# Attention stage: the causal mask on the diagonal key-by-query score blocks moves from the Tensor engine to the Vector engine

A Trainium2 kernel in raw Bass, reviewed for correctness before it was run.

## The reference

~~~python
import numpy as np
import jax
import jax.numpy as jnp
def _softmax(x, axis=-1):
    return jax.nn.softmax(x, axis=axis)
def _gelu(x):
    return jax.nn.gelu(x, approximate=True)
def _silu(x):
    return jax.nn.silu(x)
def _sigmoid(x):
    return jax.nn.sigmoid(x)
def _layernorm(x, axis=-1, eps=1e-05):
    m = jnp.mean(x, axis=axis, keepdims=True)
    v = jnp.var(x, axis=axis, keepdims=True)
    return (x - m) / jnp.sqrt(v + eps)
def _scatter_add(tgt, idx, src, axis=0):
    return tgt.at[idx].add(src)
def _segment_sum(src, seg, n):
    return jax.ops.segment_sum(src, seg, n)
kernel_name = 'mk_prb_d2_jaxref_r4_2d12f4'
def setup_inputs(seed: int=0):
    np.random.seed(seed)
    _w = jnp.asarray
    def _L0_attn_setup():
        import jax, jax.numpy as jnp
        import numpy as np
        HIDDEN = 512
        NUM_HEADS = 16
        HEAD_SIZE = HIDDEN // NUM_HEADS
        SEQ = 512
        BATCH = 2
        def alibi_causal_bias(seq_len: int, num_heads: int) -> jnp.ndarray:
            i = jnp.arange(seq_len)[:, None]
            j = jnp.arange(seq_len)[None, :]
            dist = -(i - j).astype(jnp.float32)
            causal = jnp.where(j > i, -jnp.inf, 0.0)
            base = jnp.where(j > i, 0.0, dist) + causal
            if num_heads <= 8:
                slopes = jnp.asarray([1.0 / 2 ** k for k in range(num_heads)], jnp.float32)
            else:
                slopes = jnp.asarray([1.0 / 2 ** (k / 2) for k in range(num_heads)], jnp.float32)
            return slopes[None, :, None, None] * dist[None, None] * (j <= i)[None, None] + causal[None, None]
        key = jax.random.key(seed)
        ks = jax.random.split(key, 3)
        sd = 1.0 / np.sqrt(HIDDEN)
        return {'x': jax.random.normal(ks[0], (BATCH, SEQ, HIDDEN), jnp.float32), 'Wqkv': jax.random.normal(ks[1], (HIDDEN, 3 * HIDDEN), jnp.float32) * sd, 'bqkv': jnp.zeros((3 * HIDDEN,), jnp.float32), 'Wo': jax.random.normal(ks[2], (HIDDEN, HIDDEN), jnp.float32) * sd, 'bo': jnp.zeros((HIDDEN,), jnp.float32)}
    _L0_attn_in = _L0_attn_setup()
    def _L0_ffn_setup():
        import jax, jax.numpy as jnp
        import numpy as np
        H = 512
        key = jax.random.key(seed)
        ks = jax.random.split(key, 10)
        s = 1.0 / np.sqrt(H)
        x = jax.random.normal(ks[0], (4, 512, H), dtype=jnp.float32)
        Wg = jax.random.uniform(ks[1], (2, H), jnp.float32, -s, s)
        W0a = jax.random.uniform(ks[2], (2 * H, H), jnp.float32, -s, s)
        b0a = jax.random.uniform(ks[3], (2 * H,), jnp.float32, -s, s)
        W0b = jax.random.uniform(ks[4], (H, 2 * H), jnp.float32, -s, s)
        b0b = jax.random.uniform(ks[5], (H,), jnp.float32, -s, s)
        W1a = jax.random.uniform(ks[6], (2 * H, H), jnp.float32, -s, s)
        b1a = jax.random.uniform(ks[7], (2 * H,), jnp.float32, -s, s)
        W1b = jax.random.uniform(ks[8], (H, 2 * H), jnp.float32, -s, s)
        b1b = jax.random.uniform(ks[9], (H,), jnp.float32, -s, s)
        return {'x': x, 'Wg': Wg, 'W0a': W0a, 'b0a': b0a, 'W0b': W0b, 'b0b': b0b, 'W1a': W1a, 'b1a': b1a, 'W1b': W1b, 'b1b': b1b}
    _L0_ffn_in = _L0_ffn_setup()
    def _L1_attn_setup():
        import jax, jax.numpy as jnp
        import numpy as np
        EPS = 1e-05
        CHUNK = 128
        def lightning_attn(q, k, v, ld, chunk=CHUNK):
            b, n, h, d = q.shape
            nc = n // chunk
            idx = jnp.arange(chunk)
            diff = idx[:, None] - idx[None, :]
            mask = diff >= 0
            D = jnp.exp(ld[:, None, None] * jnp.where(mask, diff, 0)) * mask
            q_decay = jnp.exp(ld[None, :] * (idx + 1)[:, None])
            k_decay = jnp.exp(ld[None, :] * (chunk - 1 - idx)[:, None])
            chunk_decay = jnp.exp(ld * chunk)
            qc = jnp.moveaxis(q.reshape(b, nc, chunk, h, d), 1, 0)
            kc = jnp.moveaxis(k.reshape(b, nc, chunk, h, d), 1, 0)
            vc = jnp.moveaxis(v.reshape(b, nc, chunk, h, d), 1, 0)
            def step(S, inp):
                qb, kb, vb = inp
                scores = jnp.einsum('bchd,bshd->bhcs', qb, kb) * D[None]
                o_intra = jnp.einsum('bhcs,bshd->bchd', scores, vb)
                o_inter = jnp.einsum('bchd,bhde->bche', qb, S) * q_decay[None, :, :, None]
                S_new = chunk_decay[None, :, None, None] * S + jnp.einsum('bshd,bshe->bhde', kb * k_decay[None, :, :, None], vb)
                return (S_new, o_intra + o_inter)
            S0 = jnp.zeros((b, h, d, d), dtype=q.dtype)
            S_final, oc = jax.lax.scan(step, S0, (qc, kc, vc))
            out = jnp.moveaxis(oc, 0, 1).reshape(b, n, h, d)
            return (out, S_final)
        def group_rmsnorm_fused_gate(o, gate, w, num_heads):
            b, n, d = o.shape
            hd = d // num_heads
            o = o * jax.nn.sigmoid(gate)
            og = o.reshape(b, n, num_heads, hd)
            og = og * jax.lax.rsqrt(jnp.mean(og * og, axis=-1, keepdims=True) + EPS)
            return og.reshape(b, n, d) * w
        key = jax.random.key(seed)
        ks = jax.random.split(key, 10)
        B, N, D, H = (2, 1024, 512, 16)
        HD = D // H
        s = 1.0 / np.sqrt(D)
        x = jax.random.normal(ks[0], (B, N, D), dtype=jnp.float32)
        log_decay = -jax.random.uniform(ks[1], (H,), dtype=jnp.float32, minval=0.01, maxval=1.0)
        Wq = jax.random.normal(ks[2], (D, D), dtype=jnp.float32) * s
        Wk = jax.random.normal(ks[3], (D, D), dtype=jnp.float32) * s
        Wv = jax.random.normal(ks[4], (D, D), dtype=jnp.float32) * s
        Wo = jax.random.normal(ks[5], (D, D), dtype=jnp.float32) * s
        Wg1 = jax.random.normal(ks[6], (D, HD), dtype=jnp.float32) * s
        Wg2 = jax.random.normal(ks[7], (HD, D), dtype=jnp.float32) / np.sqrt(HD)
        norm_w = jnp.ones((D,), dtype=jnp.float32)
        return {'x': x, 'log_decay': log_decay, 'Wq': Wq, 'Wk': Wk, 'Wv': Wv, 'Wo': Wo, 'Wg1': Wg1, 'Wg2': Wg2, 'norm_w': norm_w}
    _L1_attn_in = _L1_attn_setup()
    def _L1_ffn_setup():
        import jax, jax.numpy as jnp
        import numpy as np
        EPS = 1e-08
        def _quantize(w):
            gamma = jnp.mean(jnp.abs(w))
            return jnp.clip(jnp.round(w / (gamma + EPS)), -1.0, 1.0)
        def _bitlinear(x, w):
            return jnp.matmul(x, _quantize(w).T)
        key = jax.random.key(seed)
        k1, k2, k3, k4 = jax.random.split(key, 4)
        d, h = (512, 1408)
        x = jax.random.normal(k1, (4, 512, d), dtype=jnp.float32)
        w1 = jax.random.normal(k2, (h, d), dtype=jnp.float32)
        w2 = jax.random.normal(k3, (h, d), dtype=jnp.float32)
        w3 = jax.random.normal(k4, (d, h), dtype=jnp.float32)
        return {'x': x, 'w1': w1, 'w2': w2, 'w3': w3}
    _L1_ffn_in = _L1_ffn_setup()
    _d = {'L0_attn_x': _L0_attn_in['x'], 'L0_attn_Wqkv': _L0_attn_in['Wqkv'], 'L0_attn_bqkv': _L0_attn_in['bqkv'], 'L0_attn_Wo': _L0_attn_in['Wo'], 'L0_attn_bo': _L0_attn_in['bo'], 'L0_ffn_Wg': _L0_ffn_in['Wg'], 'L0_ffn_W0a': _L0_ffn_in['W0a'], 'L0_ffn_b0a': _L0_ffn_in['b0a'], 'L0_ffn_W0b': _L0_ffn_in['W0b'], 'L0_ffn_b0b': _L0_ffn_in['b0b'], 'L0_ffn_W1a': _L0_ffn_in['W1a'], 'L0_ffn_b1a': _L0_ffn_in['b1a'], 'L0_ffn_W1b': _L0_ffn_in['W1b'], 'L0_ffn_b1b': _L0_ffn_in['b1b'], 'L1_attn_log_decay': _L1_attn_in['log_decay'], 'L1_attn_Wq': _L1_attn_in['Wq'], 'L1_attn_Wk': _L1_attn_in['Wk'], 'L1_attn_Wv': _L1_attn_in['Wv'], 'L1_attn_Wo': _L1_attn_in['Wo'], 'L1_attn_Wg1': _L1_attn_in['Wg1'], 'L1_attn_Wg2': _L1_attn_in['Wg2'], 'L1_attn_norm_w': _L1_attn_in['norm_w'], 'L1_ffn_w1': _L1_ffn_in['w1'], 'L1_ffn_w2': _L1_ffn_in['w2'], 'L1_ffn_w3': _L1_ffn_in['w3']}
    _x0 = _d['L0_attn_x']
    _d['L0_attn_x'] = jax.random.normal(jax.random.fold_in(jax.random.key(seed), 1), (1, 2048, 512), dtype=_x0.dtype)
    del _x0
    return _d
def reference(L0_attn_x, L0_attn_Wqkv, L0_attn_bqkv, L0_attn_Wo, L0_attn_bo, L0_ffn_Wg, L0_ffn_W0a, L0_ffn_b0a, L0_ffn_W0b, L0_ffn_b0b, L0_ffn_W1a, L0_ffn_b1a, L0_ffn_W1b, L0_ffn_b1b, L1_attn_log_decay, L1_attn_Wq, L1_attn_Wk, L1_attn_Wv, L1_attn_Wo, L1_attn_Wg1, L1_attn_Wg2, L1_attn_norm_w, L1_ffn_w1, L1_ffn_w2, L1_ffn_w3):
    def _L0_attn_ref(x, Wqkv, bqkv, Wo, bo):
        import jax, jax.numpy as jnp
        import numpy as np
        HIDDEN = 512
        NUM_HEADS = 16
        HEAD_SIZE = HIDDEN // NUM_HEADS
        SEQ = 512
        BATCH = 2
        def alibi_causal_bias(seq_len: int, num_heads: int) -> jnp.ndarray:
            i = jnp.arange(seq_len)[:, None]
            j = jnp.arange(seq_len)[None, :]
            dist = -(i - j).astype(jnp.float32)
            causal = jnp.where(j > i, -jnp.inf, 0.0)
            base = jnp.where(j > i, 0.0, dist) + causal
            if num_heads <= 8:
                slopes = jnp.asarray([1.0 / 2 ** k for k in range(num_heads)], jnp.float32)
            else:
                slopes = jnp.asarray([1.0 / 2 ** (k / 2) for k in range(num_heads)], jnp.float32)
            return slopes[None, :, None, None] * dist[None, None] * (j <= i)[None, None] + causal[None, None]
        b, s, h = x.shape
        scale = 1.0 / np.sqrt(HEAD_SIZE)
        qkv = x @ Wqkv + bqkv
        q, k, v = jnp.split(qkv, 3, axis=-1)
        def heads(t):
            return t.reshape(b, s, NUM_HEADS, HEAD_SIZE).transpose(0, 2, 1, 3)
        q, k, v = (heads(q), heads(k), heads(v))
        scores = jnp.einsum('bhid,bhjd->bhij', q, k) * scale
        scores = scores + alibi_causal_bias(s, NUM_HEADS)
        attn = jax.nn.softmax(scores, axis=-1)
        out = jnp.einsum('bhij,bhjd->bhid', attn, v)
        out = out.transpose(0, 2, 1, 3).reshape(b, s, NUM_HEADS * HEAD_SIZE)
        return out @ Wo + bo
    def _L0_ffn_ref(x, Wg, W0a, b0a, W0b, b0b, W1a, b1a, W1b, b1b):
        import jax, jax.numpy as jnp
        import numpy as np
        H = 512
        scores = jax.nn.softmax(jnp.einsum('bsh,eh->bse', x, Wg), axis=-1)
        top_expert = jnp.argmax(scores, axis=-1)
        h0 = jax.nn.gelu(jnp.einsum('bsh,fh->bsf', x, W0a) + b0a, approximate=False)
        out0 = jnp.einsum('bsf,hf->bsh', h0, W0b) + b0b
        h1 = jax.nn.relu(jnp.einsum('bsh,fh->bsf', x, W1a) + b1a)
        out1 = jnp.einsum('bsf,hf->bsh', h1, W1b) + b1b
        mask0 = (top_expert == 0).astype(x.dtype)[..., None]
        return out0 * mask0 + out1 * (1.0 - mask0)
    def _L1_attn_ref(x, log_decay, Wq, Wk, Wv, Wo, Wg1, Wg2, norm_w):
        import jax, jax.numpy as jnp
        import numpy as np
        EPS = 1e-05
        CHUNK = 128
        def lightning_attn(q, k, v, ld, chunk=CHUNK):
            b, n, h, d = q.shape
            nc = n // chunk
            idx = jnp.arange(chunk)
            diff = idx[:, None] - idx[None, :]
            mask = diff >= 0
            D = jnp.exp(ld[:, None, None] * jnp.where(mask, diff, 0)) * mask
            q_decay = jnp.exp(ld[None, :] * (idx + 1)[:, None])
            k_decay = jnp.exp(ld[None, :] * (chunk - 1 - idx)[:, None])
            chunk_decay = jnp.exp(ld * chunk)
            qc = jnp.moveaxis(q.reshape(b, nc, chunk, h, d), 1, 0)
            kc = jnp.moveaxis(k.reshape(b, nc, chunk, h, d), 1, 0)
            vc = jnp.moveaxis(v.reshape(b, nc, chunk, h, d), 1, 0)
            def step(S, inp):
                qb, kb, vb = inp
                scores = jnp.einsum('bchd,bshd->bhcs', qb, kb) * D[None]
                o_intra = jnp.einsum('bhcs,bshd->bchd', scores, vb)
                o_inter = jnp.einsum('bchd,bhde->bche', qb, S) * q_decay[None, :, :, None]
                S_new = chunk_decay[None, :, None, None] * S + jnp.einsum('bshd,bshe->bhde', kb * k_decay[None, :, :, None], vb)
                return (S_new, o_intra + o_inter)
            S0 = jnp.zeros((b, h, d, d), dtype=q.dtype)
            S_final, oc = jax.lax.scan(step, S0, (qc, kc, vc))
            out = jnp.moveaxis(oc, 0, 1).reshape(b, n, h, d)
            return (out, S_final)
        def group_rmsnorm_fused_gate(o, gate, w, num_heads):
            b, n, d = o.shape
            hd = d // num_heads
            o = o * jax.nn.sigmoid(gate)
            og = o.reshape(b, n, num_heads, hd)
            og = og * jax.lax.rsqrt(jnp.mean(og * og, axis=-1, keepdims=True) + EPS)
            return og.reshape(b, n, d) * w
        b, n, d = x.shape
        H = log_decay.shape[0]
        hd = d // H
        q = jax.nn.silu(jnp.einsum('bnd,de->bne', x, Wq).reshape(b, n, H, hd))
        k = jax.nn.silu(jnp.einsum('bnd,de->bne', x, Wk).reshape(b, n, H, hd))
        v = jax.nn.silu(jnp.einsum('bnd,de->bne', x, Wv).reshape(b, n, H, hd))
        o, _ = lightning_attn(q, k, v, log_decay)
        o = o.reshape(b, n, d)
        gate = jnp.einsum('bnk,kd->bnd', jnp.einsum('bnd,dk->bnk', x, Wg1), Wg2)
        o = group_rmsnorm_fused_gate(o, gate, norm_w, H)
        return jnp.einsum('bnd,de->bne', o, Wo)
    def _L1_ffn_ref(x, w1, w2, w3):
        import jax, jax.numpy as jnp
        import numpy as np
        EPS = 1e-08
        def _quantize(w):
            gamma = jnp.mean(jnp.abs(w))
            return jnp.clip(jnp.round(w / (gamma + EPS)), -1.0, 1.0)
        def _bitlinear(x, w):
            return jnp.matmul(x, _quantize(w).T)
        x1 = _bitlinear(x, w1)
        x2 = _bitlinear(x, w2)
        hidden = jax.nn.sigmoid(x1) * x2
        return _bitlinear(hidden, w3)
    x = L0_attn_x
    xn = _layernorm(x, axis=-1)
    x = x + _L0_attn_ref(xn, L0_attn_Wqkv, L0_attn_bqkv, L0_attn_Wo, L0_attn_bo) + _L0_ffn_ref(xn, L0_ffn_Wg, L0_ffn_W0a, L0_ffn_b0a, L0_ffn_W0b, L0_ffn_b0b, L0_ffn_W1a, L0_ffn_b1a, L0_ffn_W1b, L0_ffn_b1b)
    xn = _layernorm(x, axis=-1)
    x = x + _L1_attn_ref(xn, L1_attn_log_decay, L1_attn_Wq, L1_attn_Wk, L1_attn_Wv, L1_attn_Wo, L1_attn_Wg1, L1_attn_Wg2, L1_attn_norm_w) + _L1_ffn_ref(xn, L1_ffn_w1, L1_ffn_w2, L1_ffn_w3)
    return x
_drawn_inputs = setup_inputs
def setup_inputs(seed=0):
    import zlib
    import numpy as np
    out = dict(_drawn_inputs(seed))
    spreads = {'L0_attn_bqkv': (0.0, 0.1), 'L0_attn_bo': (0.0, 0.1), 'L1_attn_norm_w': (1.0, 0.6)}
    factors = {'L0_ffn_b0a': 3.993,
     'L0_ffn_b1a': 3.256,
     'L1_attn_log_decay': 54.142,
     'L1_attn_Wq': 64.0,
     'L1_attn_Wk': 64.0,
     'L1_attn_Wv': 21.368,
     'L1_attn_Wo': 8.0,
     'L1_attn_Wg1': 22.824,
     'L1_attn_Wg2': 23.052}
    for name, (base, spread) in spreads.items():
        noise = np.random.default_rng([zlib.crc32(name.encode()), seed]).standard_normal(out[name].shape)
        drawn = base * np.exp(spread * noise) if base else spread * noise
        out[name] = jnp.asarray(drawn.astype(out[name].dtype))
    for name, factor in factors.items():
        out[name] = (out[name] * factor).astype(out[name].dtype)
    return out
~~~

## The kernel before

This version passed the check below.

Parts that the change does not touch are left out, as marked.

~~~python
from contextlib import ExitStack
import numpy as np
import concourse.bass as bass
from concourse import mybir
F32 = mybir.dt.float32
F32R = mybir.dt.float32r
BF16 = mybir.dt.bfloat16
U32, I32 = mybir.dt.uint32, mybir.dt.int32
ALU = mybir.AluOpType
ACT = mybir.ActivationFunctionType
AX = mybir.AxisListType
P = 128
T = 2048
D = 512
KT = D // P
CH = 512
NCH = T // CH
NH = 16
HD = D // NH
HPG = P // HD
TT = CH // P
QT = T // P
NT = QT + 1
FH = 1024
FT = FH // P
GH = 1408
GT = GH // P
LN_EPS = 1e-5
NEG = -1e30
class Stage:
# ... lines 31 to 38 left out
    def sb(self, name, shape, dt=F32):
        return self.stack.enter_context(self.nc.sbuf_tensor(f"{self.name}_{name}", shape, dt))
    def ps(self, name, shape):
        return self.stack.enter_context(self.nc.psum_tensor(f"{self.name}_{name}", shape, F32))
    def sem(self, name):
        self.sems.append(self.nc.alloc_semaphore(f"{self.name}_{name}"))
# ... lines 45 to 69 left out
class WeightSplit:
# ... lines 71 to 100 left out
    def wait(self, pe, n=None):
        pe.wait_ge(self.lo_done, len(self.pieces) if n is None else n)
class Quantizer:
    WIDTH = GH // 2
    PIECES = D * GH // P // WIDTH
# ... lines 106 to 114 left out
    def run(self, pool):
# ... lines 116 to 121 left out
        def magnitude(out, x):
            step(pool.tensor_scalar(self.above[:], x, 0.0, 2.0, ALU.max, ALU.mult))
            step(pool.tensor_tensor(out, self.above[:], x, ALU.subtract))
        def add(acc, x):
            step(pool.tensor_tensor(acc, acc, x, ALU.add))
        def fold(buf, n):
# ... lines 128 to 193 left out
class TokenNorm:
    LINKS = 5
    def __init__(self, st, x, xh, xl, ident, turned_out, eps, raw=None):
        self.raw = x if raw is None else raw
        self.x, self.xh, self.xl, self.ident, self.out, self.eps = x, xh, xl, ident, turned_out, eps
# ... lines 199 to 267 left out
LOADS = 4
def normed_qkv_stage(nc, early, w_d, bqk_d, bv_d, x_d, cst_d, wg_d, diff, xn_d, qh_d, ql_d, kh_d, kl_d, v_d, alibi):
    NQK, NP = 2 * KT, 2 * KT + TT
    STATS_AT, ROOT_AT, NORM_AT, GATES_AT, TURN_AT, HIGH_AT, LOW_AT = 0, 1, 2, 4, 5, 6, 7
    with Stage(nc, "qkv") as st:
# ... lines 273 to 301 left out
        def _(sp):
# ... lines 303 to 308 left out
            for t in range(TT):
                sp.dma_start(x[0][:, t, :], rows_of(x_d, 0)[:, t, :]).then_inc(first_in[t], 16)
            sp.dma_start(early.cst[:], cst_d).then_inc(ident_in, 16)
            sp.dma_start(bqk[:], bqk_d).then_inc(b_in, 16)
            sp.dma_start(bv[:], bv_d).then_inc(b_in, 16)
# ... lines 314 to 393 left out
        def _(dve):
            def first_tile(t):
                dve.wait_ge(first_in[t], 16)
            def chunk_in(c):
                return lambda t: dve.wait_ge(x_in[c % 2], ((c + 1) // 2) * 16) if t == 0 else None
            def low(n):
                dve.wait_ge(hi_ready, n + 1)
                dve.tensor_tensor(lo[:, n % 4, :], full[:, n % 4, :], hi[:, n % 4, :].bitcast(F32),
                                  ALU.subtract).then_inc(lo_ready, 1)
            def gates(c):
                for t in range(TT):
# ... lines 405 to 408 left out
                    dve.tensor_tensor_reduce(out=product[:], in0=x[c % 2][:, t, :], in1=wg[:, 0, :], scale=1.0, scalar=0.0,
                                             op0=ALU.mult, op1=ALU.add, accum_out=diff[:, n:n + 1]).then_inc(gated, 1)
            dve.memset(eps[:], LN_EPS).then_inc(eps_set, 1)
            norm.stats(dve, 0, first_tile)
# ... lines 413 to 415 left out
            dve.wait_ge(ident_in, 16)
            for i, t in enumerate((early.ident, early.neg_q, early.neg_k)):
                dve.tensor_copy(t[:], early.cst[:, i, :]).then_inc(bf_ready, 1)
            dve.wait_ge(wg_in, 16)
            dve.tensor_tensor(wg[:, 0, :], wg[:, 0, :], wg[:, 1, :], ALU.subtract).then_inc(wg_ready, 1)
# ... lines 421 to 423 left out
            for c in range(NCH):
                for m in range(NP):
                    dve.wait_ge(made, c * NP + m + 1)
                    if m < NQK:
# ... lines 428 to 430 left out
                        dve.tensor_scalar(full[:, m % 4, :], acc[:, m % 4, :], bqk[:, m:m + 1],
                                          float(HD) ** -0.5 if m < KT else 1.0,
                                          ALU.add, ALU.mult).then_inc(taken, 1)
                        if m:
                            low(n - 1)
                    else:
                        t = m - NQK
                        if t == 0:
                            low(c * NQK + NQK - 1)
                            if c:
                                dve.wait_ge(v_stored, c * 16)
                        dve.tensor_tensor(vb[:, t, :], acc[:, m % 4, :], bv[:], ALU.add).then_inc(taken, 1)
                    if c + 1 < NCH:
                        if m == STATS_AT:
# ... lines 445 to 462 left out
QROWS, SROWS, KROWS = 3 * HD, 3 * HD + 4, 3 * HD + 6
MAIN = [(c, kt) for c in range(NCH) for kt in range(TT * (c + 1))]
UNITS = [(t, g) for t in range(QT) for g in range(t // TT + 1)]
NS = len(MAIN)
NPAIR = NH // 2
CHUNK_END = [sum(TT * (b + 1) for b in range(c + 1)) for c in range(NCH)]
LEAD, FIRST_LEAD = 28, 20
MAX_LAG, STORE_LAG, FETCH_LAG, FETCH_BEFORE = 2, 2, 8, 3
def main_span(c, kt):
    off = max(kt - TT * c, 0) * P
    return off, min(off, CH - 2 * P)
def unit_span(t, g):
    width = CH if g < t // TT else (t % TT + 1) * P
    return width, max(width, 2 * P)
def units_ahead(g):
    return min(FIRST_LEAD + 3 * (g // 2), g + LEAD, NPAIR * NS)
def step_of_unit(v):
    return -1 if v < FIRST_LEAD else next(g for g in range(0, NPAIR * NS, 2) if units_ahead(g + 2) > v)
def first_step_of(n):
    return n // NCH * NS + (CHUNK_END[n % NCH - 1] if n % NCH else 0)
def last_unit_of(n):
    return n // NCH * NS + CHUNK_END[n % NCH] - 1
class Route:
    def __init__(self, st):
        self.diff = st.sb("diff", [P, QT])
        self.idx, self.take = st.sb("idx", [P, NT], U32), st.sb("take", [P, NT], U32)
        self.f0, self.f1, self.expert = st.sb("f0", [P, NT]), st.sb("f1", [P, NT]), st.sb("expert", [P, NT], I32)
class Router:
    PAD, PARTS = 16, 5
    def __init__(self, st, rt, room, cst_d, ids_d, dump_d, idx_d, out):
        self.rt, self.cst_d, self.ids_d, self.dump_d, self.idx_d, self.out = rt, cst_d, ids_d, dump_d, idx_d, out
        cst, work = room
        self.cst = cst[:, 0:2 * P + NT + QT]
        self.tri, self.ones = cst[:, 0:P], cst[:, P:2 * P]
        self.starts, self.token = cst[:, 2 * P:2 * P + NT], cst[:, 2 * P + NT:2 * P + NT + QT]
        n = self.PARTS * (self.PAD + QT)
        self.counts_all = work[:, 0:n]
        self.counts = work[:, 0:n].rearrange("p (a b) -> p a b", a=self.PARTS)
        self.rank, self.place = work[:, n:n + NT], work[:, n + NT:n + NT + QT]
        self.base = work[:, n + 2 * NT:n + 2 * NT + 1]
        self.ids, self.pos = st.sb("ids", [P, QT], U32), st.sb("pos", [P, QT], U32)
        self.cst_in, self.ids_in = st.sem("route_cst_in"), st.sem("route_ids_in")
        self.cleared, self.counted = st.sem("route_cleared"), st.sem("route_counted")
# ... lines 506 to 508 left out
    def load(self, eng):
        eng.dma_start(self.cst, self.cst_d).then_inc(self.cst_in, 16)
        eng.dma_start(self.ids[:], self.ids_d).then_inc(self.ids_in, 16)
    def count(self, dve):
# ... lines 513 to 517 left out
        for i in range(self.PARTS - 1):
            shift = 2 ** i
            chain.link(dve.tensor_tensor(self.counts[:, i + 1, pad:], self.counts[:, i, pad:],
                                         self.counts[:, i, pad - shift:pad + QT - shift], ALU.add))
        assert chain.n == self.PARTS
    def ranks(self, pe):
        pad = self.PAD
        pe.wait_ge(self.cst_in, 16)
        pe.wait_ge(self.counted, self.PARTS)
        pe.matmul(self.out[:, 0:QT], self.tri, self.counts[:, 0, pad:], start=True, stop=False)
        pe.matmul(self.out[:, 0:QT], self.ones, self.counts[:, 4, pad - 1:pad - 1 + QT], start=False, stop=True)
        pe.matmul(self.out[:, QT:NT], self.ones, self.counts[:, 4, pad + QT - 1:pad + QT], start=True, stop=True
                  ).then_inc(self.ranked, 1)
    def places(self, dve):
# ... lines 532 to 534 left out
        dve.wait_ge(self.rank_taken, 1)
        rank = self.rank[:, 0:QT]
        chain = Chain(dve, self.step, 0)
        chain.link(dve.tensor_scalar(rt.f0[:], self.starts, self.rank[:, QT:NT], None, ALU.is_lt))
        chain.link(dve.tensor_scalar(rt.f1[:], rt.f0[:], -1.0, 1.0, ALU.mult, ALU.add))
        chain.link(dve.tensor_copy(rt.expert[:], rt.f1[:]))
        chain.link(dve.tensor_reduce(self.base, rt.f0[:], AX.X, ALU.add))
        chain.link(dve.tensor_scalar(self.base, self.base, float(P), None, ALU.mult))
        chain.link(dve.tensor_tensor(self.place, self.token, rank, ALU.subtract))
        chain.link(dve.tensor_scalar(self.place, self.place, self.base, None, ALU.add))
        chain.link(dve.tensor_tensor(rank, rank, self.place, ALU.subtract))
        chain.link(dve.tensor_scalar(rank, rank, -1.0, None, ALU.add))
        chain.link(dve.tensor_tensor(rank, rank, first, ALU.mult))
        chain.link(dve.tensor_tensor(self.place, self.place, rank, ALU.add))
        dve.tensor_copy(self.pos[:], self.place).then_inc(self.placed, 1)
    def store(self, pool):
        by_place = self.idx_d.rearrange("(j p) a -> p (j a)", p=P)
        pool.wait_ge(self.ids_in, 16)
        pool.dma_start(self.idx_d, self.dump_d).then_inc(self.filled, 16)
        pool.wait_ge(self.filled, 16)
        pool.wait_ge(self.placed, 1)
        for t in range(QT):
            pool.indirect_dma_start(self.idx_d, bass.IndirectOffsetOnAxis(ap=self.pos[:, t:t + 1], axis=0),
                                    self.ids[:, t:t + 1], None).then_inc(self.scattered, 16)
        pool.wait_ge(self.scattered, QT * 16)
        pool.dma_start(self.rt.idx[:], by_place, allow_slow_non_contiguous=True).then_inc(self.idx_in, 16)
        pool.wait_ge(self.idx_in, 16)
def attention_stage(nc, early, aq_d, ak_d, qh_d, ql_d, kh_d, kl_d, v_d, rows_d, att_d, sum_d, rt, route_d, w, ahead, ternary):
    with Stage(nc, "att") as st:
        cst, ident, neg_q, neg_k = early.cst, early.ident, early.neg_q, early.neg_k
        qs, ks = ([Early.operands(t) for t in pair] for pair in ((w.wah, w.wal), (w.wbh, w.wbl)))
        vs = [st.sb(f"vs{i}", [P, QT, 4 * HD]) for i in range(2)]
        probs = st.sb("probs", [P, 4, 2, CH])
        maxes = st.sb("maxes", [P, 2, QT, NCH])
        negmax = st.sb("negmax", [P, 2, TT])
        turned = st.sb("turned", [P, P])
        split = turned[:].rearrange("p (t a h) -> p a h t", t=TT, h=2)[:, 0:2]
        rows = [st.sb(f"rows{i}", [P, TT, HD]) for i in range(2)]
        att = st.sb("att", [P, 2, CH])
        scores = st.ps("scores", [P, 2, 2, CH])
        unit = st.ps("unit", [P, 2, CH])
        outp = st.ps("outp", [P, 2, CH])
        turned_set, ones_set = st.sem("turned_set"), st.sem("ones_set")
        pair_in = [st.sem(f"pair_in{i}") for i in range(2)]
        v_in, row_in, rows_stored = ([st.sem(f"{n}{i}") for i in range(2)] for n in ("v_in", "row_in", "rows_stored"))
        unit_made, unit_taken = st.sem("unit_made"), st.sem("unit_taken")
        max_step, rows_ready = st.sem("max_step"), st.sem("rows_ready")
        scored, exped, summed = st.sem("scored"), st.sem("exped"), st.sem("summed")
        copied, stored = st.sem("copied"), [st.sem(f"stored{i}") for i in range(2)]
        block = st.block()
        MAX_LINKS = 3
        SPLIT_FROM, SPLIT_EVERY = 25, 3
        NG, NN = NPAIR * NS, NPAIR * NCH
        ws = WeightSplit(st, FH, ahead, 2)
        quantizer = Quantizer(st, ternary)
        router = Router(st, rt, quantizer.raw, *route_d, outp[:, 1, :])
        def v_cols(h):
            return slice(h * 2 * HD, (h + 1) * 2 * HD)
        def load_values(eng, p):
            eng.dma_start(vs[p % 2][:, :, HD:3 * HD], v_d[:, p * 2 * HD:(p + 1) * 2 * HD].rearrange(
                "(t p) d -> p t d", p=P)).then_inc(v_in[p % 2], 16)
        @block.sync
        def _(sp):
            def queries(p, t):
                load_queries(sp, qs[p % 2], p, t, qh_d, ql_d, aq_d, pair_in[p % 2])
            def keys(p, t):
                load_keys(sp, ks[p % 2], p, t, kh_d, kl_d, ak_d, pair_in[p % 2])
            first, late, whole = slice(0, T - CH), slice(T - CH, T), slice(0, T)
            def store(p, c):
                n = p * NCH + c
                sp.wait_ge(copied, n + 1)
                for h in range(2):
                    o, s = (HD, 0) if h == 0 else (2 * HD, 3 * HD)
                    sp.dma_start(att_d[(p * 2 + h) * HD:(p * 2 + h + 1) * HD, c * CH:(c + 1) * CH],
                                 att[o:o + HD, c % 2, :]).then_inc(stored[c % 2], 16)
                    sp.dma_start(sum_d[p * 2 + h:p * 2 + h + 1, c * CH:(c + 1) * CH], att[s:s + 1, c % 2, :]
                                 ).then_inc(stored[c % 2], 16)
            queries(1, first)
            queries(1, late)
            keys(1, whole)
            load_values(sp, 1)
            for p in range(NPAIR):
                if p:
                    store(p - 1, NCH - 1)
                    if p + 1 < NPAIR:
                        sp.wait_ge(summed, p * NS)
                        queries(p + 1, late)
                        keys(p + 1, whole)
                        load_values(sp, p + 1)
                store(p, 0)
                store(p, 1)
                if p + 2 < NPAIR:
                    sp.wait_ge(scored, p * NS + NS - QT)
                    queries(p + 2, first)
                store(p, 2)
            store(NPAIR - 1, NCH - 1)
        @block.tensor
        def _(pe):
            def unit_product(v, h):
                p, (t, g) = v // NS, UNITS[v % NS]
                par = p % 2
                width, cover = unit_span(t, g)
                if p and v % NS == 0 and h == 0:
                    pe.wait_ge(pair_in[par], (p + 1) // 2 * 3 * LOADS * 16)
                if v:
                    pe.wait_ge(unit_taken, 2 * v + h - 1)
                diag = g == t // TT
                last = pe.matmul(unit[:, h, 0:cover], qs[par][0:SROWS, h, t * P:(t + 1) * P],
                                 ks[par][0:SROWS, h, g * CH:g * CH + cover], start=True, stop=not diag)
                if diag:
                    last = pe.matmul(unit[:, h, width - P:width], ident[:], neg_q[:], start=False, stop=True)
                last.then_inc(unit_made, 1)
            def score(g):
                p, (c, kt) = g // NS, MAIN[g % NS]
                par, n = p % 2, p * NCH + c
                off, start = main_span(c, kt)
                if kt == 0:
                    pe.wait_ge(row_in[n % 2], (n // 2 + 1) * 16)
                if g % NS == 0:
                    pe.wait_ge(v_in[par], (p // 2 + 1) * 16)
                if g == 0:
                    pe.wait_ge(ones_set, 2)
                if g >= 2:
                    pe.wait_ge(exped, g - 1)
                for h in range(2):
                    diag = kt >= TT * c
                    last = pe.matmul(scores[:, g % 2, h, start:CH], ks[par][:, h, kt * P:(kt + 1) * P],
                                     qs[par][:, h, c * CH + start:(c + 1) * CH], start=True, stop=not diag)
                    if diag:
                        last = pe.matmul(scores[:, g % 2, h, off:off + P], ident[:], neg_k[:],
                                         start=False, stop=True)
                last.then_inc(scored, 1)
            def sums(g):
                p, (c, kt) = g // NS, MAIN[g % NS]
                n = p * NCH + c
                off, _ = main_span(c, kt)
                pe.wait_ge(exped, g + 1)
                if kt == 0 and n == 1:
                    pe.wait_ge(router.rank_taken, 1)
                if kt == 0 and n >= 2:
                    pe.wait_ge(copied, n - 1)
                for h in range(2):
                    last = pe.matmul(outp[v_cols(h), c % 2, off:CH], vs[p % 2][:, kt, v_cols(h)],
                                     probs[:, g % 4, h, off:CH], start=kt == 0, stop=kt == TT * (c + 1) - 1,
                                     skip_group_check=True)
                last.then_inc(summed, 1)
            for v in range(FIRST_LEAD):
                if v == TT:
                    router.ranks(pe)
                for h in range(2):
                    unit_product(v, h)
            for g in range(0, NG, 2):
                units = range(units_ahead(g), units_ahead(g + 2))
                if units:
                    unit_product(units[0], 0)
                score(g)
                if units:
                    unit_product(units[0], 1)
                score(g + 1)
                if units:
                    unit_product(units[1], 0)
                    unit_product(units[1], 1)
                if g:
                    sums(g - 2)
                    sums(g - 1)
                for v in units[2:]:
                    unit_product(v, 0)
                    unit_product(v, 1)
            sums(NG - 2)
            sums(NG - 1)
        @block.scalar
        def _(act):
            def copy_out(p, c):
                n = p * NCH + c
                act.wait_ge(summed, p * NS + CHUNK_END[c])
                if n >= 2:
                    act.wait_ge(stored[c % 2], n // 2 * 64)
                act.activation(att[:, c % 2, :], outp[:, c % 2, :], ACT.Copy).then_inc(copied, 1)
            def store_rows(n):
                act.wait_ge(rows_ready, n + 1)
                for r in range(2 * 2):
                    act.dma_start(rows_d[n, r, :].rearrange("(t b q) -> b t q", t=TT, q=HD), rows[n % 2][r:P:HD, :, :]
                                  ).then_inc(rows_stored[n % 2], 16)
            def fetch_rows(n):
                p, c = divmod(n, NCH)
                act.wait_ge(rows_stored[n % 2], (n // 2 + 1) * 64)
                act.dma_start(qs[p % 2][SROWS:SROWS + 2, :, c * CH:(c + 1) * CH].bitcast(F32),
                              rows_d[n].rearrange("(a h) q -> a h q", h=2)).then_inc(row_in[n % 2], 16)
            def stored_at(n):
                made = step_of_unit(min(last_unit_of(n) + MAX_LAG, NG - 1))
                return made + STORE_LAG if made >= 0 else -1
            def fetched_at(n):
                return min(stored_at(n) + FETCH_LAG, first_step_of(n) - FETCH_BEFORE) if stored_at(n) >= 0 else -1
            def move_rows(g):
                for n in range(NN):
                    if stored_at(n) == g:
                        store_rows(n)
                for n in range(NN):
                    if fetched_at(n) == g:
                        fetch_rows(n)
            router.load(act)
            load_values(act, 0)
            move_rows(-1)
            for g in range(NG):
                p, (c, kt) = g // NS, MAIN[g % NS]
                off, _ = main_span(c, kt)
                act.wait_ge(scored, g + 1)
                if g >= 4:
                    act.wait_ge(summed, g - 3)
                act.activation(probs[:, g % 4, :, off:CH], scores[:, g % 2, :, off:CH], ACT.Exp).then_inc(exped, 1)
                if kt == 2 and g > 2:
                    copy_out((g - 3) // NS, MAIN[(g - 3) % NS][0])
                move_rows(g)
                piece, between = divmod(g - SPLIT_FROM, SPLIT_EVERY)
                if g >= SPLIT_FROM and not between and piece < len(ahead):
                    ws.hi(act, piece)
            copy_out(NPAIR - 1, NCH - 1)
            for i in range(2):
                act.wait_ge(stored[i], NN // 2 * 64)
        @block.vector
        def _(dve):
            def take(v, h):
                t, g = UNITS[v % NS]
                width, _ = unit_span(t, g)
                dve.wait_ge(unit_made, 2 * v + h + 1)
                dve.tensor_reduce(maxes[:, h, t, g:g + 1], unit[:, h, 0:width], AX.X, ALU.max).then_inc(unit_taken, 1)
            def finish_max(n, link):
                c = n % NCH
                if link == 0:
                    dve.wait_ge(unit_taken, 2 * (last_unit_of(n) + 1))
                    if n:
                        dve.wait_ge(rows_ready, n)
                    ins = dve.tensor_reduce(negmax[:], maxes[:, :, c * TT:(c + 1) * TT, 0:c + 1], AX.X, ALU.max, negate=True)
                else:
                    dve.wait_ge(max_step, n * MAX_LINKS + link)
                if link == 1:
                    ins = dve.tensor_copy(split[:, 0].bitcast(F32R), negmax[:])
                if link == 2:
                    ins = dve.tensor_tensor(split[:, 1].bitcast(F32R), negmax[:], split[:, 0], ALU.subtract)
                if link == 3:
                    if n >= 2:
                        dve.wait_ge(rows_stored[n % 2], n // 2 * 64)
                    dve.transpose(rows[n % 2][:].rearrange("p t q -> p (t q)"), turned[:]).then_inc(rows_ready, 1)
                else:
                    ins.then_inc(max_step, 1)
            router.count(dve)
            dve.wait_ge(turned_set, 1)
            link_at = {2 * last_unit_of(n) + 2 + link: (n, link) for n in range(NN) for link in range(MAX_LINKS + 1)}
            for v in range(NG + 2):
                if v == FIRST_LEAD:
                    router.places(dve)
                for h in range(2):
                    if v < NG:
                        take(v, h)
                    if 2 * v + h in link_at:
                        finish_max(*link_at[2 * v + h])
        @block.gpsimd
        def _(pool):
            pool.memset(turned[:], 0.0).then_inc(turned_set, 1)
            for i in range(2):
                pool.memset(vs[i][:].rearrange("p t (a b) -> p t a b", b=HD)[:, :, 0:4:3, :], 1.0).then_inc(ones_set, 1)
            pool.wait_ge(exped, 1)
            router.store(pool)
            for j in range(len(ahead)):
                ws.load(pool, j)
                if j:
                    ws.lo(pool, j - 1)
            ws.lo(pool, len(ahead) - 1)
            quantizer.run(pool)
def attention_constants():
    i, j = np.arange(P)[:, None], np.arange(P)[None, :]
    cst = np.stack([np.eye(P), np.where(j > i, NEG, 0.0), np.where(i > j, NEG, 0.0)], axis=1).astype(np.float32)
    slope = np.float32([1.0 / 2 ** (h / 2) for h in range(NH)])
    hi = (slope.view(np.uint32) & np.uint32(0xFFFFF000)).view(np.float32)
    lo = slope - hi
    pos = np.arange(T, dtype=np.float32)
    one = np.ones(T, np.float32)
    q = np.stack([np.stack([-pos, hi[h] * one, -pos, lo[h] * one]) for h in range(NH)])
    k = np.stack([np.stack([hi[h] * one, pos, lo[h] * one, pos, one, one]) for h in range(NH)])
    return cst, q.reshape(NH * 4, T), k.reshape(NH * 6, T)
class ExpertWeights:
    def __init__(self, st, early, up_d, down_d, wo_d):
        self.wah, self.wbh = early.wah, early.wbh
        self.wal, self.wbl = (st.sb(n, [P, 2, KT * FH], F32R) for n in ("wal", "wbl"))
        self.woh, self.wol = st.sb("woh", [P, KT, D], F32R), st.sb("wol", [P, KT, D], F32R)
        def pieces(e):
# ... lines 821 to 828 left out
def projection_stage(nc, w, rt, xg, spread_d, xn_d, x_d, att_d, sum_d, out_d):
    HC = CH // 2
    NHC, PER = T // HC, HC // P
    QUAD = P // NCH
    with Stage(nc, "proj") as st:
# ... lines 834 to 879 left out
        def _(pe):
            def widen(n):
# ... lines 882 to 885 left out
                for k in range(KT):
                    last = pe.matmul(wide[n % 2][:, k, :], spread[heads, k, :], inv[heads, s], start=True, stop=True)
                last.then_inc(widened, 1)
            pe.wait_ge(spread_in, 16)
# ... lines 890 to 920 left out
        def _(dve):
# ... lines 922 to 934 left out
            for n in range(NHC):
# ... lines 936 to 939 left out
                for t in range(PER):
                    i = n * PER + t
                    dve.wait_ge(made, i + 1)
                    dve.tensor_tensor(y[:, i % 4, :], y[:, i % 4, :], acc[:, i % 4, :], ALU.add).then_inc(added, 1)
        @block.gpsimd
        def _(pool):
# ... lines 946 to 953 left out
def experts_stage(nc, w, rt, xg, ident, ba_d, bb_d, bo_d, xn_d, x1a_d, x1_d):
    HT = FT // 2
    with Stage(nc, "moe") as st:
# ... lines 957 to 978 left out
        def _(pe):
            def expert_cols(weights, e, a):
                return weights[:, bass.ds(e, 1), a:a + CH].rearrange("p a n -> p (a n)")
            def products(out, xh, xl, weights_h, weights_l, e, a, first, last):
                wh, wl = expert_cols(weights_h, e, a), expert_cols(weights_l, e, a)
                pe.matmul(out, xh, wh, start=first, stop=False)
                pe.matmul(out, xl, wh, start=False, stop=False)
                return pe.matmul(out, xh, wl, start=False, stop=last)
# ... lines 987 to 1069 left out
        def _(dve):
# ... lines 1071 to 1073 left out
            def select(j):
                if j:
                    dve.wait_ge(z_ready, 2 * j)
                dve.scalar_tensor_tensor(out=bsel[:].rearrange("p a n -> p (a n)"), in0=ba[:, 0, :], scalar=rt.f0[:, j:j + 1],
                                         in1=ba[:, 1, :], op0=ALU.mult, op1=ALU.add).then_inc(selected, 1)
            def z_half(j, half):
                dve.wait_ge(upped, 2 * j + half + 1)
                dve.wait_ge(selected, j + 1)
                if j:
                    dve.wait_ge(gelued, 2 * j + half - 1)
                    dve.wait_ge(relued, 2 * j + half - 1)
                dve.tensor_tensor(z[:, half, :], up[:, half, :], bsel[:, half, :], ALU.add).then_inc(z_ready, 1)
            def mix(j, half):
                dve.wait_ge(gelued, 2 * j + half + 1)
                dve.wait_ge(relued, 2 * j + half + 1)
                dve.scalar_tensor_tensor(out=g[:, half, :], in0=g[:, half, :], scalar=rt.f0[:, j:j + 1],
                                         in1=r[:, half, :], op0=ALU.mult, op1=ALU.add).then_inc(mixed, 1)
            def h_low(j, half):
                dve.wait_ge(hh_ready, 2 * j + half + 1)
                dve.tensor_tensor(htl[:, half], ht[:, half], hth[:, half].bitcast(F32), ALU.subtract).then_inc(hl_ready, 1)
            def down_bias(j):
                if j:
                    dve.wait_ge(based, j)
                dve.scalar_tensor_tensor(out=bdn[:], in0=bb[:, 0, :], scalar=rt.f0[:, j:j + 1],
                                         in1=bb[:, 1, :], op0=ALU.mult, op1=ALU.add).then_inc(bdn_ready, 1)
            def finish(j):
                dve.wait_ge(downed, j + 1)
                dve.wait_ge(based, j + 1)
                dve.tensor_tensor(y[j % 3][:], y[j % 3][:], down[:, j % 2, :], ALU.add).then_inc(added, 1)
            x_low(0)
            dve.wait_ge(b_ready, 3)
# ... lines 1105 to 1130 left out
        def _(pool):
# ... lines 1132 to 1143 left out
            def base(j):
                pool.wait_ge(bdn_ready, j + 1)
                pool.wait_ge(fetched[j % 3], (j // 3 + 1) * 16)
                pool.tensor_tensor(y[j % 3][:], y[j % 3][:], bdn[:], ALU.add).then_inc(based, 1)
            def put(j):
                pool.wait_ge(added, j + 1)
# ... lines 1150 to 1154 left out
            pool.wait_ge(b_ready, 2)
            pool.tensor_tensor(bb[:, 1, :], bb[:, 1, :], bo[:], ALU.add).then_inc(b_ready, 1)
            fetch_x(2)
            fetch_rows(0)
# ... lines 1159 to 1174 left out
def glu_stage(nc, w1_d, w2_d, w3_d, xh_d, xl_d, resid_d, out_d):
    LOAD = 3
    with Stage(nc, "glu") as st:
# ... lines 1178 to 1195 left out
        LEAD = 2 * GT
# ... lines 1197 to 1203 left out
        def _(sp):
            load_weights(sp, 0)
            for r, par, c in chunk_loop(sp):
                sp.wait_ge(downed, c * GT + GT)
                sp.dma_start(xh[par][:].bitcast(F32), tok(feat(xh_d), c)).then_inc(x_in[par], 16)
                sp.dma_start(xl[par][:].bitcast(F32), tok(feat(xl_d), c)).then_inc(x_in[par], 16)
                sp.wait_ge(y_ready, c + 1)
                sp.dma_start(resid[:], some_rows(resid_d, c)).then_inc(r_in, 16)
        @block.tensor
        def _(pe):
            pe.sem_inc(downed, LEAD)
            for r, par, c in chunk_loop(pe):
# ... lines 1216 to 1225 left out
                def down_product(f):
# ... lines 1227 to 1233 left out
                    last.then_inc(downed, 1)
                pe.wait_ge(x_in[par], r * 32 + 32)
                up_product(0)
                up_product(1)
# ... lines 1238 to 1260 left out
        def _(dve):
# ... lines 1262 to 1265 left out
            for r, par, c in chunk_loop(dve):
# ... lines 1267 to 1279 left out
                dve.wait_ge(downed, c * GT + GT + LEAD)
                dve.tensor_tensor(y[:], resid[:], down[:], ALU.add).then_inc(added, 1)
                dve.wait_ge(added, c + 2)
                dve.sem_inc(y_ready, 1)
# ... lines 1284 to 1291 left out
NI = TT * KT
BANKS = 2
class Ring:
    READER = {"q": "act", "k": "act", "v": "act", "gk": "act", "norm": "dve", "turn": "dve", "out": "dve"}
# ... lines 1296 to 1312 left out
def lightning_stage(nc, cst_d, w_d, wg1_d, wg2_d, decay_p_d, decay_f_d, norm_w_d, x_d, zh_d, zl_d, out_d):
    with Stage(nc, "lin") as st:
        NC = 4 * P + HD + KT * P + P + 1
# ... lines 1316 to 1367 left out
        LINKS = 5
# ... lines 1369 to 1407 left out
        def _(pe):
            def slot(kind, c, n=0):
# ... lines 1410 to 1412 left out
                return bank(kind, c, n)
            def projected(kind, c, n, w, x_first=False):
                out, s = slot(kind, c, n), slice(n * P, (n + 1) * P)
                for k in range(KT):
# ... lines 1417 to 1453 left out
            def gates(c):
# ... lines 1455 to 1461 left out
                last.then_inc(gate_made, 1)
            def scores(c, t):
                s = slice(t * P, (t + 1) * P)
                if t == 0:
# ... lines 1466 to 1470 left out
                for g in range(KT):
                    for h in range(HPG):
                        rows = slice(h * HD, (h + 1) * HD)
                        last = pe.matmul(wide[:, h, g * P:(g + 1) * P], kt_[rows, g, s], qt[rows, g, s],
                                         start=True, stop=True)
                last.then_inc(scored, 1)
            def updates(c, t):
                n = c * TT + t
# ... lines 1479 to 1557 left out
        def _(act):
# ... lines 1559 to 1596 left out
            for c in range(NCH):
                if c:
                    square(c - 1)
                    act.wait_ge(scored, c * TT)
                    act.wait_ge(qd_ready, c * KT)
                for g in range(KT):
# ... lines 1603 to 1637 left out
        def _(dve):
# ... lines 1639 to 1656 left out
            def chunk_in(c):
                return lambda t: dve.wait_ge(x_in, c * 16) if t == 0 else None
            def norm_low(c):
                for t in range(TT):
# ... lines 1661 to 1669 left out
            def decay(c, t, g):
                n = (c * TT + t) * KT + g
                dve.wait_ge(scored, c * TT + t + 1)
                if n >= KT:
                    dve.wait_ge(o_made, n - KT + 1)
                dve.tensor_tensor(dec[:, g], wide[:, :, g * P:(g + 1) * P], pair_decay[:, g * HPG:(g + 1) * HPG, :],
                                  ALU.mult).then_inc(score_taken, 1)
            def advance(c, t):
# ... lines 1678 to 1686 left out
                if n:
                    dve.wait_ge(o_made, n * KT)
                dve.tensor_tensor(state[(n + 1) % 2][:], decayed[:], fresh[:], ALU.add).then_inc(state_ready, 1)
            dve.memset(state[0][:], 0.0).then_inc(zeroed, 1)
            dve.memset(eps[:], LN_EPS).then_inc(zeroed, 1)
# ... lines 1692 to 1700 left out
            dve.tensor_copy(k_decay[:].rearrange("p (h d) -> p h d", d=HD),
                            k_decay16[:].rearrange("p (h a) -> p h a", a=1).to_broadcast([P, NH, HD])).then_inc(masked, 1)
            dve.wait_ge(masked, KT + 1)
            for c in range(NCH):
# ... lines 1705 to 1709 left out
                for g in range(KT):
                    wait_taken(dve, "q", c, g)
                    dve.tensor_tensor(qd[:, g, :].rearrange("p (t c) -> p t c", c=P),
                                      qt[:, g, :].rearrange("p (t c) -> p t c", c=P),
                                      q_decay[:, g:g + 1, :].to_broadcast([P, TT, P]), ALU.mult).then_inc(qd_ready, 1)
                if c:
                    normalize(c - 1)
# ... lines 1717 to 1761 left out
def build(nc, i, out):
    def dram(name, shape, dt=F32):
        return nc.dram_tensor(name, shape, dt).ap()
# ... lines 1765 to 1793 left out
def kernel(**inputs):
# ... lines 1795 to 1806 left out
    arrays = {
# ... lines 1808 to 1814 left out
        "Wg1": _np.tile(a["L1_attn_Wg1"], (1, HPG)),
# ... lines 1816 to 1822 left out
    for name, v in arrays.items():
        given[f"in_{name}"] = _np.ascontiguousarray(v)
        aps[name] = nc.dram_tensor(f"in_{name}", v.shape, _mybir.dt.from_np(v.dtype), kind="ExternalInput").ap()
    out = nc.dram_tensor("out", (T, D), F32, kind="ExternalOutput").ap()
# ... lines 1827 to 1830 left out
~~~

## The change

The change takes the identity-times-`neg_k` matmul out of each diagonal score step, so the Tensor engine issues one closed matmul per head. The Vector engine instead adds the mask from `cst[:, 2, :]` in place to the 128-column diagonal block of both heads in PSUM. A new semaphore, `hid_later`, tells the Scalar engine when a diagonal step may be exponentiated. The mask additions are slotted into the Vector engine's stream of unit maxima at the points where the Tensor engine issues the matching scores.

~~~diff
--- before.py
+++ after.py
@@ -579,16 +579,19 @@
         v_in, row_in, rows_stored = ([st.sem(f"{n}{i}") for i in range(2)] for n in ("v_in", "row_in", "rows_stored"))
         unit_made, unit_taken = st.sem("unit_made"), st.sem("unit_taken")
         max_step, rows_ready = st.sem("max_step"), st.sem("rows_ready")
         scored, exped, summed = st.sem("scored"), st.sem("exped"), st.sem("summed")
+        hid_later = st.sem("hid_later")
         copied, stored = st.sem("copied"), [st.sem(f"stored{i}") for i in range(2)]
         block = st.block()
         MAX_LINKS = 3
         SPLIT_FROM, SPLIT_EVERY = 25, 3
         NG, NN = NPAIR * NS, NPAIR * NCH
         ws = WeightSplit(st, FH, ahead, 2)
         quantizer = Quantizer(st, ternary)
         router = Router(st, rt, quantizer.raw, *route_d, outp[:, 1, :])
+        def diagonals(g):
+            return g // NS * QT + sum(kt >= TT * c for c, kt in MAIN[:g % NS])
         def v_cols(h):
             return slice(h * 2 * HD, (h + 1) * 2 * HD)
         def load_values(eng, p):
             eng.dma_start(vs[p % 2][:, :, HD:3 * HD], v_d[:, p * 2 * HD:(p + 1) * 2 * HD].rearrange(
@@ -656,14 +659,10 @@
                     pe.wait_ge(ones_set, 2)
                 if g >= 2:
                     pe.wait_ge(exped, g - 1)
                 for h in range(2):
-                    diag = kt >= TT * c
                     last = pe.matmul(scores[:, g % 2, h, start:CH], ks[par][:, h, kt * P:(kt + 1) * P],
-                                     qs[par][:, h, c * CH + start:(c + 1) * CH], start=True, stop=not diag)
-                    if diag:
-                        last = pe.matmul(scores[:, g % 2, h, off:off + P], ident[:], neg_k[:],
-                                         start=False, stop=True)
+                                     qs[par][:, h, c * CH + start:(c + 1) * CH], start=True, stop=True)
                 last.then_inc(scored, 1)
             def sums(g):
                 p, (c, kt) = g // NS, MAIN[g % NS]
                 n = p * NCH + c
@@ -738,8 +737,10 @@
             for g in range(NG):
                 p, (c, kt) = g // NS, MAIN[g % NS]
                 off, _ = main_span(c, kt)
                 act.wait_ge(scored, g + 1)
+                if kt >= TT * c:
+                    act.wait_ge(hid_later, diagonals(g) + 1)
                 if g >= 4:
                     act.wait_ge(summed, g - 3)
                 act.activation(probs[:, g % 4, :, off:CH], scores[:, g % 2, :, off:CH], ACT.Exp).then_inc(exped, 1)
                 if kt == 2 and g > 2:
@@ -776,15 +777,27 @@
                         dve.wait_ge(rows_stored[n % 2], n // 2 * 64)
                     dve.transpose(rows[n % 2][:].rearrange("p t q -> p (t q)"), turned[:]).then_inc(rows_ready, 1)
                 else:
                     ins.then_inc(max_step, 1)
+            def mask_later(g):
+                c, kt = MAIN[g % NS]
+                if kt >= TT * c:
+                    block_ = scores[:, g % 2, :, (kt - TT * c) * P:(kt - TT * c + 1) * P]
+                    dve.wait_ge(scored, g + 1)
+                    dve.tensor_tensor(block_, block_, cst[:, 2:3, :].to_broadcast([P, 2, P]), ALU.add).then_inc(hid_later, 1)
             router.count(dve)
             dve.wait_ge(turned_set, 1)
             link_at = {2 * last_unit_of(n) + 2 + link: (n, link) for n in range(NN) for link in range(MAX_LINKS + 1)}
-            for v in range(NG + 2):
+            masked_at = {}
+            for g in range(NG):
+                v = units_ahead(g - g % 2)
+                masked_at.setdefault(2 * v + 1 + g % 2 if v < NG else 2 * (NG + 2), []).append(g)
+            for v in range(NG + 3):
                 if v == FIRST_LEAD:
                     router.places(dve)
                 for h in range(2):
+                    for g in masked_at.get(2 * v + h, ()):
+                        mask_later(g)
                     if v < NG:
                         take(v, h)
                     if 2 * v + h in link_at:
                         finish_max(*link_at[2 * v + h])
~~~

## The check

The check is the build for the chip, then a run in the instruction-level simulator with its race detector on. The run must end, and the outputs must be finite and agree with the reference within bounds. The ways it can end:

A. it passes
B. a data race: two accesses to the same memory (SBUF, PSUM or DRAM) that nothing orders, a PSUM bank conflict among them
C. a semaphore race: a wait that different increments can meet, or an increment or clear that is not ordered with a wait and can change what the wait sees
D. deadlock or hang: instructions wait on each other for ever, whether the build finds the cycle, the simulator stops, or the run times out
E. NaN or inf turns up in an output or on the way
F. wrong values: finite, but they differ from the reference by more than the check allows
G. a read of memory that was never written or still holds another tile's data, or an access out of bounds
H. the build refuses the kernel: no space, an operand or instruction that the hardware rules do not allow, or a check of the builder such as low-precision accumulation
I. the chip stops the program with an error

## The review, before the run

**Order on the score banks (highest risk).** `scores` is [P, 2, 2, 512] fp32, so each (parity, head) pair is one bank.
- PE writes step g. DVE reads and writes it after `dve.wait_ge(scored, g + 1)`. ACT reads it after `act.wait_ge(hid_later, diagonals(g) + 1)`.
- PE reuses the parity at g+2 only after `exped >= g+1`. That implies exp(g), and therefore mask(g), so the chain DVE→ACT→PE is closed.
- While DVE masks parity g%2, PE can be writing only the other parity, `unit` or `outp`. ACT can be reading only the other parity or `outp`. The Trainium skill's PSUM page makes any two engines on one bank and quadrant a collision; no such pair is found.

**Counts.** Each pair has 4 chunks × 4 diagonal steps = 16 = QT, so `g // NS * QT` is right.
- g=8 is (c=1, kt=4): `diagonals(8)` = 4, so the wait is for 5, and the fifth mask is g=8.
- Mask positions never decrease with g, so DVE increments `hid_later` in step order. The total is 128, and ACT's last wait at g=319 is for 128.
- DVE is the only incrementer of `hid_later`, and PE the only one of `scored`.

**Deadlock (least trusted place).** DVE now blocks on `scored` between takes, while PE blocks on `unit_taken`.
- With u = `units_ahead(g)` for even g, PE issues unit(u,0), score(g), unit(u,1), score(g+1), unit(u+1,0).
- Positions 2u+1 and 2u+2 make DVE run take(u,0), mask(g), take(u,1), mask(g+1), take(u+1,0). This is the same order, and each PE wait is on a take that precedes it.
- Each step has three units below g=16 and two from there to g=290. It has none from g=292, where `units_ahead` is 320. No step has exactly one, so `units[1]` is always safe.
- From g=292 masks go to position 644, that is v=322, h=0, and `range(NG + 3)` reaches it. The last `link_at` keys are 640 to 643.
- Those last links wait only for `rows_stored[1] >= 960`. The final contribution is chunk n=29, stored at ACT step 266. Masks up to g=291 sit before the tail, so ACT reaches step 266.
- `store_rows(31)` runs after step 292, which is (c=2, kt=0) and needs no mask. The first tail mask is g=300.
- In general link 3 of n waits for the rows of n-2. Their last units are at least 12 apart, while the store trails its unit by at most four steps. The masks ACT needs therefore come earlier in DVE order. For example, n=5 at position 107 needs ACT step 16.
- `store_rows(n)` at step s+2 needs link 3 at 2·(last unit+2)+1. Mask(s+2) is later, since `units_ahead(s+2)` exceeds that unit.
- `router.places` still precedes take(20,0), and mask(0) is at 41.

**Shapes and operands.** `scores[:, g % 2, :, ...]` and the broadcast `cst[:, 2:3, :]` are both [128, 2, 128]. The block starts at (kt−4c)·128 = `off`, inside the written `start:CH`; for the last diagonal that is 384 within 256:512. One input is PSUM and one SBUF, which respects the PSUM page's limit of one PSUM tensor input for VectorE. The output is fp32, so the 4-byte write rule holds.

**Mask content.** Index 2 is `np.where(i > j, NEG, 0.0)` with key on partitions and query on columns, the same matrix that `neg_k` copies. `early.cst` is loaded and waited for in the qkv stage. Its allocation is not shown, but no attention-stage line shown writes it.

**PSUM state.** Every score matmul is now `start=True, stop=True`, so the next use of a bank overwrites it. The DVE write does not alter the written-bits and no later accumulation depends on them.

**Numerics.** A finite score plus −1e30 goes to Exp and becomes zero, as before.

**Resources.** One more semaphore and no new SBUF or PSUM.

Chances: A 90%, B 2%, C 1%, D 3%, E 0.5%, F 1%, G 1%, H 1%, I 0.5%.

Forecast: A

## The result

The version passed the check. It also gave the right result on a Trainium2 chip.

## An earlier try

An earlier version of this change deadlocked:

~~~text
DeadlockException: Deadlock detected!
simulate(): machine quiescent with 13 timeline(s) still parked — deadlock:
  core 0 I-1836: parked on SemWait { wait: SyncWait { sync_type: semaphore, id: 118, ant_name: Some("att_copied"), wait_mode: sem_ge_imm, wait_value: Some(30), wait_reg: None }, receive_overhead_ns: 0 }
  core 0 I-5227: parked on DeviceAcquire { device: Engine { engine: PE, component: WAIT_STAGE }, role: OTHER, parts: DeviceParts { mask: 65535, mode: 0 } }
  core 0 I-5227: parked on SemWait { wait: SyncWait { sync_type: semaphore, id: 115, ant_name: Some("att_exped"), wait_mode: sem_ge_imm, wait_value: Some(294), wait_reg: None }, receive_overhead_ns: 29 }
  core 0 I-5228: parked on DeviceAcquire { device: Engine { engine: PE, component: WAIT_STAGE }, role: OTHER, parts: DeviceParts { mask: 65535, mode: 0 } }
  core 0 I-5230: parked on DeviceAcquire { device: Engine { engine: PE, component: WAIT_STAGE }, role: OTHER, parts: DeviceParts { mask: 65535, mode: 0 } }
  core 0 I-6723: parked on SemWait { wait: SyncWait { sync_type: semaphore, id: 113, ant_name: Some("att_rows_ready"), wait_mode: sem_ge_imm, wait_value: Some(32), wait_reg: None }, receive_overhead_ns: 4 }
[cut]
~~~

From that version to this one:

~~~diff
--- before.py
+++ after.py
@@ -772,36 +772,37 @@
                     ins = dve.tensor_copy(split[:, 0].bitcast(F32R), negmax[:])
                 if link == 2:
                     ins = dve.tensor_tensor(split[:, 1].bitcast(F32R), negmax[:], split[:, 0], ALU.subtract)
                 if link == 3:
                     if n >= 2:
                         dve.wait_ge(rows_stored[n % 2], n // 2 * 64)
                     dve.transpose(rows[n % 2][:].rearrange("p t q -> p (t q)"), turned[:]).then_inc(rows_ready, 1)
                 else:
                     ins.then_inc(max_step, 1)
-            def hide_later(g):
+            def mask_later(g):
                 c, kt = MAIN[g % NS]
                 if kt >= TT * c:
                     block_ = scores[:, g % 2, :, (kt - TT * c) * P:(kt - TT * c + 1) * P]
                     dve.wait_ge(scored, g + 1)
                     dve.tensor_tensor(block_, block_, cst[:, 2:3, :].to_broadcast([P, 2, P]), ALU.add).then_inc(hid_later, 1)
             router.count(dve)
             dve.wait_ge(turned_set, 1)
             link_at = {2 * last_unit_of(n) + 2 + link: (n, link) for n in range(NN) for link in range(MAX_LINKS + 1)}
-            hidden_at = {}
+            masked_at = {}
             for g in range(NG):
-                hidden_at.setdefault(min(units_ahead(g // 2 * 2) + g % 2, NG + 1), []).append(g)
-            for v in range(NG + 2):
+                v = units_ahead(g - g % 2)
+                masked_at.setdefault(2 * v + 1 + g % 2 if v < NG else 2 * (NG + 2), []).append(g)
+            for v in range(NG + 3):
                 if v == FIRST_LEAD:
                     router.places(dve)
-                for g in hidden_at.get(v, ()):
-                    hide_later(g)
                 for h in range(2):
+                    for g in masked_at.get(2 * v + h, ()):
+                        mask_later(g)
                     if v < NG:
                         take(v, h)
                     if 2 * v + h in link_at:
                         finish_max(*link_at[2 * v + h])
         @block.gpsimd
         def _(pool):
             pool.memset(turned[:], 0.0).then_inc(turned_set, 1)
             for i in range(2):
                 pool.memset(vs[i][:].rearrange("p t (a b) -> p t a b", b=HD)[:, :, 0:4:3, :], 1.0).then_inc(ones_set, 1)
~~~

## Which parts matter

Each of these was run through the same check:

- the change without its part at lines 660 to 665 (from `diag = kt >= TT * c`) of the kernel before: passed the check

## Why

**The deadlock order decided this change.** The earlier try failed there, and its numbers show how. NS = 40, so steps 280–319 are pair 7; chunk 2 is steps 292–303, with diagonals 300–303. From g=292, `units_ahead` is 320, which equals NG.

In the earlier try, the key `min(units_ahead(g // 2 * 2) + g % 2, NG + 1)` put every even tail mask at v=320, ahead of both h passes. The links of chunk n=31 have keys 640–643, that is v=320 and v=321. DVE's code order was therefore mask(300), then link 0, and later link 3, which raises `rows_ready` to 32.

On ACT, `stored_at(31)` = 292, so the wait for `rows_ready` 32 stands after exp 292 and before exp 293. On PE, score(295) waits for `exped` 294 and stands ahead of score(300).

The cycle follows. ACT waits for DVE's link 3. Link 3 stands behind mask(300), which waits for `scored` 301. PE cannot reach score(300), because score(295) needs exp 293. The tool shows `att_rows_ready` at 32 and `att_exped` at 294. `att_copied` at 30 is a bystander: that copy comes at ACT step 294. The DVE line lies in the cut part, so its place is inferred from the code.

**The repair.** Tail masks now go to `2 * (NG + 2)` = 644, behind key 643. `range(NG + 3)` reaches v=322, where that key lives. With `range(NG + 2)` the tail masks would never be issued and ACT would wait at step 300 for ever (not run). The diagonals before step 292 keep to PE's order: take(u,0), mask(g), take(u,1), mask(g+1), take(u+1,0).

**Mask order matters to the count.** ACT waits by number: `act.wait_ge(hid_later, diagonals(g) + 1)`. That proves the right block is masked only if masks come in step order. The earlier try listed evens 300, 302, 316 and 318 before odd 301. After mask(300) the count is 121, so mask(302) would have made it 122, the value ACT awaits for step 301, with block 301 still unmasked. The run stopped before that, so this second slip is read from the code. Now all tail masks share one key and are appended in rising g.

**The PSUM banks.** PE writes step g; DVE waits for `scored` g+1; ACT waits for `hid_later`; PE returns to that parity at step g+2, after waiting for `exped` g+1. Without ACT's wait, DVE and ACT could meet in one bank (not run).

**The values.** `cst` index 2 is the matrix that `neg_k` copies, and the block begins at `off`. The run that kept the mask matmul as well as the DVE addition passed: masking twice still sends later keys to zero. So removing the matmul is not needed for correctness, and the full version shows that the DVE addition alone is enough.

**Not settled.** No run separates the finer `h` placement from the move of the tail masks. No timing is shown, so whether PE gains is open.

## On a chip

The result states that this version also gave the right result on a Trainium2 chip, so nothing about its values is left open by the simulator pass for that run. The Trainium skill's PSUM page says that two engines in the same bank and 32-partition quadrant at once raise an error and can corrupt data; the semaphore chain in the code keeps DVE, ACT and PE apart there. Speed on the chip is not shown.

## The review in hindsight

The forecast was right. The deciding step was placing DVE's blocking waits in PE's issue order and then treating the tail apart: "masks go to position 644" and "The last `link_at` keys are 640 to 643". That is exactly where the earlier try deadlocked, and the review also checked that `range(NG + 3)` reaches v=322. Naming the deadlock part the least trusted place was borne out.

The remark that mask positions never decrease with g also mattered, since the earlier try broke that order in the tail.

One wording is loose. "Those last links wait only for `rows_stored[1] >= 960`" skips the links' waits on `unit_taken`, `rows_ready` and `max_step`. DVE itself raises those earlier in its own order, so the conclusion stands.

## What to carry to other kernels

When work moves to an engine that already runs an in-order stream, every new wait holds up all that follows it. Lay the engines' orders side by side, and work the tail separately, where a lookahead count saturates and clamped positions pile up ahead of work that others still need. When a waiter identifies an event by a count, check that the increments come in the order the waiter assumes, the clamped end included.
